# A change to a kernel

A Trainium2 kernel in raw Bass. Each change is traced through the code before it is run; then its result is given, and at the end why.

## The inputs

From the reference program:

~~~python
kernel_name = 'mk_adj_preln_d4_adj_r2_b9b0d0'
~~~

The reference program's inputs, by name, type and shape:

~~~text
x: float32 [8, 1024, 128]
adj: int32 [8, 1024, 1024]
L0_gnn_W: float32 [128, 128]
L0_gnn_b: float32 [128]
L0_gnn_a: float32 [64, 1]
L1_gnn_kernel_1: float32 [128, 128]
L1_gnn_bias_1: float32 [128]
L1_gnn_gamma_1: float32 [128]
L1_gnn_beta_1: float32 [128]
L1_gnn_kernel_2: float32 [128, 128]
L1_gnn_bias_2: float32 [128]
L1_gnn_gamma_2: float32 [128]
L1_gnn_beta_2: float32 [128]
L2_gnn_W1: float32 [8, 128, 32]
L2_gnn_a1: float32 [8, 64]
L2_gnn_W2: float32 [256, 128]
L2_gnn_a2: float32 [256]
L3_gnn_W: float32 [128, 128]
L3_gnn_a: float32 [256]
~~~

## The kernel

This version passes the check below. Parts that the changes do not touch are left out, as marked.

~~~python
from contextlib import ExitStack
import concourse.bass as bass
from concourse import mybir
ALU = mybir.AluOpType
ACT = mybir.ActivationFunctionType
AX = mybir.AxisListType
F32 = mybir.dt.float32
BF16 = mybir.dt.bfloat16
I32 = mybir.dt.int32
U8 = mybir.dt.uint8
P = 128
BANK = 512
LN_EPS = 1e-5
BN_EPS = 1e-3
SLOPE = 0.2
LIFT = 60.0
BIG = float(2 ** 60)
NT = 8
NG = 4
def gnn_stack(nc, x, adj, L0_W, L0_b, L0_a, k1, bias1, gamma1, beta1, k2, bias2, gamma2, beta2,
              W1, a1, W2, a2, L3_W, L3_a, out):
    B, N, F = x.shape
    NTL = N // P
    HALVES = N // BANK
    EDGES = [0, 3, 6, 8]
    assert F == P and NTL == 8 and HALVES == 2
    HB = B // 2
    class Layer:
        def __init__(self, name, H, D, K, act_tiles):
            self.name, self.H, self.D, self.K = name, H, D, K
            self.W = D + 1
            self.HD, self.NC = H * D, H * D + 2 * H
            self.wide = H == 1
            self.act_tiles = act_tiles
        def turn(self, b):
            return {LA: b + 0, LB: b + B, LC: 2 * b, LD: 2 * b + 1}[self]
        def head(self, b, h):
            return b * self.H + h + (B * LA.H if self is LB else 0)
    TA = (1, 2, 4, 5, 6, 7)
    LA = Layer("l0", 4, L0_W.shape[1] // 4, 1, TA)
    LB = Layer("l2a", W1.shape[0], W1.shape[2], 1, TA)
    LC = Layer("l2b", 1, W2.shape[1], W2.shape[0] // P, ())
    LD = Layer("l3", 1, L3_W.shape[1], 1, ())
    LAYERS = [LA, LB, LC, LD]
    HM, HWM = LB.H, LB.H * LB.W
    GC = 3 * P
    NGR = len(EDGES) - 1
    U0 = 3 * NGR * NTL
    SUMS = {"M0": range(0, 4), "M1": range(4, NTL)}
    NS = 3
    ORDER_A = (("T0", 0), ("S1", 0), ("M1", 0), ("K0", 0), ("Xz", 0), ("PG", -1), ("T1", 0), ("S2", 0), ("X0", 1),
               ("K1", 0), ("T2", 0), ("PC", -1), ("S3", 0), ("X1", 1), ("K2", 0), ("T3", 0), ("nA", 1), ("Pz", -1),
               ("XT", 1), ("K3", 0), ("nF", 0), ("nB", 1), ("PA", 0), ("nC", 1), ("nm", 1), ("nD", 1), ("nE", 1),
               ("S0", 1), ("PN", 0), ("M0", 1), ("PB", 0))
    ORDER_B = (("By", 1), ("Ba", 0), ("Bl", 0), ("Bg", -1))
    ORDER_C = (("T0", 0), ("CA", -1), ("CB", -1), ("S1", 0), ("CC", -1), ("M1", 0), ("Cm", -1), ("K0", 0), ("T1", 0),
               ("CD", -1), ("S2", 0), ("K1", 0), ("T2", 0), ("CE", -1), ("S3", 0), ("K2", 0), ("c0", -1), ("T3", 0),
               ("C0", -1), ("S4", 0), ("K3", 0), ("c1", -1), ("T4", 0), ("C1", -1), ("S5", 0), ("K4", 0), ("c2", -1),
               ("T5", 0), ("C2", -1), ("S6", 0), ("K5", 0), ("T6", 0), ("S7", 0), ("CF", -1), ("DA", -1), ("nX", 0),
               ("nL", 1), ("T7", 0), ("K6", 0), ("K7", 0), ("nF", 0), ("DN", -1), ("DB", -1), ("nG", 0), ("ny", 1),
               ("DC", -1),
               ("Dm", -1), ("DD", -1), ("nA", 1), ("DE", -1), ("nN", 1), ("d0", -1), ("D0", -1), ("d1", -1),
               ("D1", -1), ("d2", -1), ("nB", 1), ("nC", 1), ("nm", 1), ("D2", -1), ("nD", 1), ("nE", 1), ("ML", 1),
               ("S0", 1), ("M0", 1), ("DF", -1))
    def walk(eng, order, piece):
        def iteration(b):
            for name, off in order:
                if 0 <= b + off < B:
                    piece(name, b + off, (b + off) % 2)
        iteration(-1)
        iteration(0)
        with eng.Fori(0, HB - 1) as i:
            for name, off in order:
                piece(name, i * 2 + (1 + off), 1 ^ (off & 1))
            for name, off in order:
                piece(name, i * 2 + (2 + off), off & 1)
        iteration(B - 1)
        iteration(B)
    x_t = x.rearrange("b (t p) f -> b p t f", p=P)
    out_t = out.rearrange("b (t p) f -> b p t f", p=P)
    x1_dram = nc.dram_tensor("x1_scratch", (B, P, NTL, F), F32, kind="Internal").ap()
    y1_dram = nc.dram_tensor("y1_scratch", (B, P, N), F32, kind="Internal").ap()
    y2_dram = nc.dram_tensor("y2_scratch", (B, P, N), F32, kind="Internal").ap()
    mask_dram = nc.dram_tensor("mask_scratch", (B, P, NTL, N), BF16, kind="Internal").ap()
    f1_dram = {L: nc.dram_tensor(f"f1_{L.name}", (B, L.H, N), F32, kind="Internal").ap() for L in LAYERS}
    with ExitStack() as ctx:
        def sb(name, shape, dt=F32):
            return ctx.enter_context(nc.sbuf_tensor(name, shape, dt))
        def sem(name):
            return ctx.enter_context(nc.semaphore(name))
        maskbuf = sb("maskbuf", [P, 2, NTL, N], BF16)
        tu = sb("tu", [P, NTL, N], BF16)
        TG = sb("TG", [P, NT + NG, N], BF16)
        T, G = TG[:, 0:NT], TG[:, NT:NT + NG]
        F1N = sb("F1N", [P, 2, N])
        F1W = sb("F1W", [P, 1, N])
        XpN = sb("XpN", [P, NTL * 6 * HWM], BF16)
        XpW = sb("XpW", [P, NTL * 6 * LD.W], BF16)
        scratch = sb("scratch", [P, NTL * HWM])
        hfN = sb("hfN", [P, NTL * HWM])
        hfW = sb("hfW", [P, NTL * LD.W])
        oN = sb("oN", [P, NTL * LB.HD])
        oW = sb("oW", [P, NTL * LD.HD])
        xcN, xsN, xnN, xcW, xnW = (sb(n, [P, NTL, F]) for n in ("xcN", "xsN", "xnN", "xcW", "xnW"))
        uN = sb("uN", [P, NTL * LB.W])
        uW = sb("uW", [P, NTL * LD.W])
        twf = tu[:, :, :].rearrange("p s n -> p (s n)")
        TW = twf[:, 0:NTL * GC].rearrange("p (s n) -> p s n", n=GC)
        UW = twf[:, NTL * GC:2 * NTL * GC].rearrange("p (s n) -> p s n", n=GC)
        xrN = TG[:, :, :].rearrange("p s n -> p (s n)").bitcast(F32)
        xrW = twf.bitcast(F32)
        adj_nat = (maskbuf[:, 1], tu)
        stage = XpN[:, 6 * NTL * LA.H * LA.W:].bitcast(I32)[:, 0:NS * N].rearrange("p (s n) -> p s n", s=NS)
        parts = (XpN[:, 0:3 * N].rearrange("p (t k f) -> p t k f", k=3, f=F),
                 XpW[:, 0:3 * N].rearrange("p (t k f) -> p t k f", k=3, f=F))
        identF = sb("identF", [P, P])
        identB = sb("identB", [P, P], BF16)
        ones = sb("ones", [P, P])
        cmean = sb("cmean", [P, P])
        wcat = {L: sb(f"wcat_{L.name}", [P, L.K, L.NC]) for L in LAYERS}
        bcat = sb("bcat", [P, LA.NC])
        k1s, k2s = sb("k1s", [P, P]), sb("k2s", [P, P])
        cols = sb("cols", [P, 8])
        mhalf, lneps = sb("mhalf", [P, NTL]), sb("lneps", [P, NTL])
        pad = sb("pad", [P, 1])
        outdeg, indeg, rin, empty = (sb(n, [P, NTL]) for n in ("outdeg", "indeg", "rin", "empty"))
        empty_all = sb("empty_all", [P, B, NTL])
        rin_all = sb("rin_all", [P, B, NTL])
        bst = [sb(f"bst{n}", [P, B * HALVES, 6]) for n in range(2)]
        bmv, bsc = sb("bmv", [P, 2, 2]), sb("bsc", [P, 2, 4])
        ps = ctx.enter_context(nc.psum_tensor("ps", [P, 8, BANK], F32))
        class Stream:
            def __init__(self, c, bank, H, **named):
                self.c, self.bank = c, bank
                self.t = dict(named)
                self.t.update({n: sb(f"{n}{c}", [P, H, NTL]) for n in ("g2", "nf2", "nbf2", "cpos", "crow")})
                self.t.update({n: sb(f"{n}{c}", [P, NTL]) for n in ("nm", "vpe", "rstd", "nmr")})
                self.t.update(ff=sb(f"ff{c}", [P, 2 * H, NTL]), bb=sb(f"bb{c}", [P, 2, H, NTL]),
                              st=sb(f"st{c}", [P, NTL, 6]), mv=sb(f"mv{c}", [P, NTL, 2]), mx=sb(f"mx{c}", [P, 1]),
                              diag=sb(f"diag{c}", [P, 2 * H]), m2=sb(f"m2{c}", [P, 2 * H]),
                              den=sb(f"den{c}", [P, 2, NTL]), empty=sb(f"empty{c}", [P, NTL]),
                              meanb=sb(f"meanb{c}", [P, LB.H * LB.W if c == "N" else LD.W]))
                self.s = {n: sem(f"{n}_{c}") for n in (
                    "proj_ps", "f", "hf", "frow_ps", "frow", "frow_out", "f1_0", "mean_ps", "mean", "mx", "diag",
                    "m2_ps", "m2", "g2", "c0", "c1", "expo", "xf", "xhi", "xr", "xmid", "xlo", "fin", "emin",
                    "eexp", "elu", "t", "t_used", "cmb", "free", "hT_ps", "hinT",
                    "stats", "moments", "nmr1", "pow", "rstd", "xn")}
                self.s.update({n: sem(n) for n in (("f1_1", "g", "ms_ps", "ms") if c == "N" else ("u",))})
        SN = Stream("N", 0, LB.H, hf=hfN, o=oN, u=uN, Xp=XpN, xr=xrN, xn=xnN)
        SW = Stream("W", 4, 1, hf=hfW, o=oW, u=uW, Xp=XpW, xr=xrW, xn=xnW)
        for L in LAYERS:
            L.S = SW if L.wide else SN
        atmp = uW[:, 0:512]
        abc = {LA: scratch[:, 1024:1088], LB: scratch[:, 0:512], LC: scratch[:, 512:768], LD: scratch[:, 768:1024]}
        q = {n: sem(n) for n in (
            "w_in", "sp_waits", "cst", "wprod", "wred", "adj_in0", "adj_in1", "adj_in2", "adj_cvt", "mT_ps", "mT",
            "mask_out", "mask_in", "deg0", "deg", "x_in", "x1", "x1_out",
            "hi", "r1", "mid", "lo", "reg_ps", "reg",
            "regT_ps", "regT", "y1_ps", "y1", "y1s", "y1_out", "bag0", "bpow0", "bs0", "bt0", "bag1", "bpow1", "bs1",
            "bt1", "y1_in", "z", "G_ps", "Gf", "y2_ps", "y2", "y2s", "y2_out",
            "y2_in", "x1_in", "yn", "ynT_ps", "x2", "emp", "empW", "xsum", "x3", "out_x", "out")}
        block = ctx.enter_context(nc.Block())
        def hinT_of(L):
            if L.wide:
                return XpW[:, 0:2 * L.K * N].bitcast(F32)
            return scratch[:, L.H * L.W * NTL:][:, 0:N] if L is LA else scratch[:, 0:N]
        def frow_of(L):
            return uW[:, 0:N] if L.wide else hfN[:, L.H * L.W * NTL:][:, 0:N] if L is LA else scratch[:, N:2 * N]
        def ms_view(L):
            return scratch[:, 0:NTL * L.H * L.W].rearrange("p (t h w) -> p t h w", h=L.H, w=L.W)
        def hf_view(L):
            return L.S.t["hf"][:, 0:NTL * L.H * L.W].rearrange("p (t h w) -> p t h w", h=L.H, w=L.W)
        def o_view(L):
            return L.S.t["o"][:, 0:NTL * L.HD].rearrange("p (t h d) -> p t h d", h=L.H, d=L.D)
        def xp_view(L):
            return L.S.t["Xp"][:, 0:NTL * 6 * L.H * L.W].rearrange("p (t k h c w) -> p t k h c w", k=3, h=L.H, c=2,
                                                                 w=L.W)
        def xt_view(L, t):
            n = 2 * L.H * L.W
            return L.S.t["xr"][:, t * n:(t + 1) * n].rearrange("p (h c w) -> p h c w", c=2, w=L.W)
        def mask_of(L, par):
            return maskbuf[:, 0] if L is LA else maskbuf[:, par]
        def x_of(par):
            return (xcN, xsN)[par]
        def y1_buf(par):
            return hfN[:, par * N:(par + 1) * N]
        def norm_turn(L, b):
            return b + 0 if L is LA or L is None else b + B
        def ms_bank(it):
            return it if it < 4 else it % 2
        def ones_before(L, t):
            return sum(1 for a in L.act_tiles if a < t)
        def wide_of(name):
            return LC if name[0] in "Cc" else LD
        @block.sync
        def _(sp):
            for dst, src in (
                (wcat[LA][:, 0, 0:LA.HD], L0_W), (k1s[:, :], k1), (k2s[:, :], k2),
                (wcat[LB][:, 0, 0:LB.HD].rearrange("p (h d) -> p h d", h=LB.H), W1.rearrange("h f d -> f h d")),
                (wcat[LC][:, :, 0:LC.HD], W2.rearrange("(k p) n -> p k n", p=P)),
                (wcat[LD][:, 0, 0:LD.HD], L3_W),
                (bcat[:, 0:LA.HD], L0_b.rearrange("(a n) -> a n", a=1).to_broadcast((P, LA.HD))),
                (abc[LA], L0_a.rearrange("n a -> a n").to_broadcast((P, 64))),
                (abc[LB], a1.rearrange("(a h) n -> a (h n)", a=1).to_broadcast((P, 512))),
                (abc[LC], a2.rearrange("(a n) -> a n", a=1).to_broadcast((P, 256))),
# ... lines 206 to 210 left out
            def wait(s, value):
                sp.wait_ge(s, value)
                sp.sem_inc(q["sp_waits"], 1)
            def store_f_rows(L, b):
                s = L.S.s
                wait(s["frow"], L.turn(b) + 1)
                sp.dma_start(f1_dram[L][b], frow_of(L)[0:L.H, :]).then_inc(s["frow_out"], 16)
                wait(s["frow_out"], L.turn(b) * 16 + 16)
            def load_f1(L, b, h):
                s = L.S.s
                if L.wide:
                    wait(s["t"], L.turn(b) * (NGR * NTL) + NGR * NTL)
                    sp.dma_start(F1W[:, 0, :], f1_dram[L][b].to_broadcast((P, N))).then_inc(s["f1_0"], 16)
                else:
                    wait(s["t"], L.head(b, h) * NTL + NTL)
                    sp.dma_start(F1N[:, h % 2, :], f1_dram[L][b, h:h + 1, :].to_broadcast((P, N)))\
                        .then_inc(s[f"f1_{h % 2}"], 16)
            def piece_a(name, b, par):
# ... lines 229 to 235 left out
                elif name == "nC":
                    store_f_rows(LA, b)
                    load_f1(LA, b, 0)
                elif name[0] == "S" and int(name[1]) + 1 < LA.H:
                    load_f1(LA, b, int(name[1]) + 1)
                elif name == "XT":
                    wait(q["mT"], b * NTL + NTL)
# ... lines 243 to 249 left out
            def piece_b(name, b, par):
                if name == "By":
                    wait(q["y1_in"], b * 16 + 16)
                    wait(q["z"], b + 1)
                    sp.dma_start(y1_buf(par), y1_dram[b]).then_inc(q["y1_in"], 16)
                elif name == "Bl":
                    wait(q["y2s"], b * 2 + 2)
                    sp.dma_start(maskbuf[:, par], mask_dram[b]).then_inc(q["mask_in"], 16)
                    wait(q["mask_in"], b * 16 + 16)
                elif name == "Bg":
                    wait(q["y2"], 2 * b + 2)
                    sp.dma_start(y2_dram[b], hfW[:, 0:N]).then_inc(q["y2_out"], 16)
# ... lines 262 to 288 left out
        def pool_rstd(pool, S, turn):
            s, t = S.s, S.t
            pool.wait_ge(s["moments"], turn * NTL + NTL)
            nc.gpsimd.tensor_tensor(t["vpe"][:, :], t["mv"][:, :, 1], lneps[:, :], ALU.add).then_inc(s["nmr1"], 1)
            nc.gpsimd.tensor_scalar(t["nm"][:, :], t["mv"][:, :, 0], -1.0, None, ALU.mult).then_inc(s["nmr1"], 1)
            pool.wait_ge(s["nmr1"], turn * 2 + 2)
            nc.gpsimd.tensor_tensor(t["rstd"][:, :], t["vpe"][:, :], mhalf[:, :], ALU.pow).then_inc(s["pow"], 1)
            pool.wait_ge(s["pow"], turn + 1)
            nc.gpsimd.tensor_tensor(t["nmr"][:, :], t["nm"][:, :], t["rstd"][:, :], ALU.mult).then_inc(s["rstd"], 1)
        def pool_parts(pool, b, L):
            s = L.S.s
            for t in range(NTL):
                pool.wait_ge(s["xhi"], L.turn(b) * NTL + (t + 1))
                nc.gpsimd.tensor_tensor(xt_view(L, t), xt_view(L, t), xp_view(L)[:, t, 0], ALU.subtract)\
                    .then_inc(s["xr"], 1)
            if L is LC:
                for t in range(NTL):
                    pool.wait_ge(s["xmid"], L.turn(b) * NTL + (t + 1))
                    nc.gpsimd.tensor_tensor(xp_view(L)[:, t, 2], xt_view(L, t), xp_view(L)[:, t, 1],
                                            ALU.subtract).then_inc(s["xlo"], 1)
        def pool_complement(pool, b, par, L, g):
            s = L.S.s
            n = (EDGES[g + 1] - EDGES[g]) * P
            for jt in range(NTL):
                at = L.turn(b) * (NGR * NTL) + (g * NTL + jt + 1)
                pool.wait_ge(s["t"], at + NGR * NTL)
                pool.wait_ge(s["t_used"], at)
                nc.gpsimd.tensor_tensor(UW[:, jt, 0:n], mask_of(L, par)[:, jt, EDGES[g] * P:EDGES[g + 1] * P],
                                        TW[:, jt, 0:n], ALU.subtract).then_inc(s["u"], 1)
        @block.gpsimd
        def _(pool):
# ... lines 320 to 331 left out
            def piece_a(name, b, par):
                if name == "nA":
                    pool_rstd(pool, SN, norm_turn(LA, b))
                elif name == "nD":
                    pool_parts(pool, b, LA)
                elif name == "PA":
                    pool_rstd(pool, SW, norm_turn(None, b))
# ... lines 339 to 359 left out
        def act_normalise(act, S, turn, xc):
            s, xn, rstd, nmr = S.s, *(S.t[n] for n in ("xn", "rstd", "nmr"))
            act.wait_ge(s["rstd"], turn + 1)
            for t in range(NTL):
                nc.scalar.activation(xn[:, t, :], xc[:, t, :], ACT.Relu, scale=rstd[:, t:t + 1],
                                     bias=nmr[:, t:t + 1]).then_inc(s["xn"], 1)
        def act_b(act, b, L):
            s, bank = L.S.s, L.S.bank
            for k in range(L.K):
                for h in range(HALVES):
                    n = k * HALVES + h
                    act.wait_ge(s["hT_ps"], hT_before(L, b) + (n + 1))
                    if L is LC:
                        nc.scalar.activation(hinT_of(L)[:, n * BANK:(n + 1) * BANK], ps[:, hT_bank(L, n), :],
                                             ACT.Identity, bias=cols[:, 7:8]).then_inc(s["hinT"], 1)
                    else:
                        nc.scalar.activation(hinT_of(L)[:, n * BANK:(n + 1) * BANK], ps[:, hT_bank(L, n), :],
                                             ACT.Relu).then_inc(s["hinT"], 1)
        def hT_before(L, b):
            return HALVES * L.turn(b) if not L.wide else b * (HALVES * (LC.K + LD.K)) + (HALVES * LC.K if L is LD else 0)
        def hT_bank(L, n):
            return 4 + n if L.wide else 2 + n
        def act_c(act, b, L):
            s, t, H2 = L.S.s, L.S.t, 2 * L.H
            fb = 4 if L.wide else 2
            act.wait_ge(s["frow_ps"], HALVES * L.turn(b) + HALVES)
            nc.scalar.activation(frow_of(L)[0:H2, :].rearrange("p (a n) -> p a n", a=2), ps[0:H2, fb:fb + 2, :],
                                 ACT.Copy).then_inc(s["frow"], 1)
            act.wait_ge(s["mean_ps"], L.turn(b) + 1)
            nc.scalar.activation(t["meanb"][:, 0:L.H * L.W], ps[:, L.S.bank + (2 if L.wide else 0), 0:L.H * L.W],
                                 ACT.Copy).then_inc(s["mean"], 1)
        def act_m(act, b, L):
            s, t = L.S.s, L.S.t
            act.wait_ge(s["g2"], L.turn(b) + 1)
            nc.scalar.activation(t["bb"][:, 0, 0:L.H, :], t["g2"][:, 0:L.H, :], ACT.Exp, bias=cols[:, 6:7])\
                .then_inc(s["expo"], 1)
            nc.scalar.activation(t["bb"][:, 1, 0:L.H, :], t["g2"][:, 0:L.H, :], ACT.Exp, scale=SLOPE)\
                .then_inc(s["expo"], 1)
            act.wait_ge(s["c1"], L.turn(b) + 1)
            nc.scalar.activation(t["crow"][:, 0:L.H, :], t["cpos"][:, 0:L.H, :], ACT.Exp, scale=SLOPE - 1.0,
                                 bias=cols[:, 6:7]).then_inc(s["expo"], 1)
        def act_d(act, b, L):
            s = L.S.s
            for t in range(NTL):
                act.wait_ge(s["xf"], L.turn(b) * NTL + (t + 1))
                nc.scalar.activation(xp_view(L)[:, t, 0], xt_view(L, t), ACT.Copy).then_inc(s["xhi"], 1)
        def act_e(act, b, L):
            s = L.S.s
            for t in range(NTL):
                act.wait_ge(s["xr"], L.turn(b) * NTL + (t + 1))
                nc.scalar.activation(xp_view(L)[:, t, 1], xt_view(L, t), ACT.Copy).then_inc(s["xmid"], 1)
        def act_sums(act, b, L, tiles):
            s = L.S.s
            act.wait_ge(s["frow_out"], L.turn(b) * 16 + 16)
            for it in tiles:
                act.wait_ge(s["ms_ps"], L.turn(b) * NTL + (it + 1))
                nc.scalar.activation(ms_view(L)[:, it], ps[:, ms_bank(it), 0:L.H * L.W].rearrange(
                    "p (h w) -> p h w", h=L.H), ACT.Copy).then_inc(s["ms"], 1)
        def act_signs(act, b, L, h):
            s, na = L.S.s, len(L.act_tiles)
            act.wait_ge(s[f"f1_{h % 2}"], f1_count(L, b, h))
            if h == 0:
                act.wait_ge(s["xlo"], L.turn(b) * NTL + NTL)
            for n, jt in enumerate(L.act_tiles):
                c = (h % 2) * na + n
                back = (c - NG) % (2 * na)
                act.wait_ge(s["t"], L.head(b, h - h % 2) * NTL + (
                    2 * NTL + (back // na) * NTL + L.act_tiles[back % na] + 1 - (2 * NTL if c < NG else 0)))
                nc.scalar.activation(G[:, c % NG, :], F1N[:, h % 2, :], ACT.Relu, scale=-BIG,
                                     bias=L.S.t["nbf2"][:, h, jt:jt + 1]).then_inc(s["g"], 1)
        def f1_count(L, b, h):
            return (b * (L.H // 2) + (h // 2 + 1 + (B * LA.H // 2 if L is LB else 0))) * 16
        def elu_turn(L, b):
            return b + 0 if L is LB else L.turn(b)
        def act_elu(act, b, L):
            act.wait_ge(L.S.s["emin"], elu_turn(L, b) + 1)
            hf = L.S.t["hf"]
            nc.scalar.activation(hf[:, 0:NTL * L.HD], hf[:, 0:NTL * L.HD], ACT.Exp).then_inc(L.S.s["eexp"], 1)
        @block.scalar
        def _(act):
# ... lines 440 to 442 left out
            def n_piece(name, b, par, L):
# ... lines 444 to 451 left out
                elif name == "nE":
                    act_e(act, b, L)
                elif name in ("M0", "M1"):
                    act_sums(act, b, L, SUMS[name])
                elif name[0] == "S":
                    act_signs(act, b, L, int(name[1]))
            def piece_a(name, b, par):
                n_piece(name, b, par, LA)
                if name in ("X0", "X1"):
                    for t in range(*((0, 4) if name == "X0" else (4, NTL))):
                        k = t % NS
                        per = len(range(k, NTL, NS))
                        act.wait_ge(q[f"adj_in{k}"], b * (16 * per) + (16 * (t // NS) + 16))
                        nc.scalar.activation(adj_nat[par][:, t, :], stage[:, k, :], ACT.Copy,
                                             accum_out=outdeg[:, t:t + 1]).then_inc(q["adj_cvt"], 1)
                elif name == "XT":
                    act.wait_ge(q["mask_out"], b * 16 + 16)
                    for t in range(NTL):
                        act.wait_ge(q["mT_ps"], b * NTL + (t + 1))
                        nc.scalar.activation(maskbuf[:, 0, t, :], ps[:, 4 + t % 4, :].bitcast(BF16), ACT.Copy,
                                             accum_out=indeg[:, t:t + 1]).then_inc(q["mT"], 1)
                elif name == "PN":
                    act_normalise(act, SW, norm_turn(None, b), xcW)
                elif name == "PB":
                    act.wait_ge(SW.s["xn"], norm_turn(None, b) * NTL + NTL)
                    nc.scalar.activation(parts[1][:, :, 0, :], xnW[:, :, :], ACT.Relu).then_inc(q["hi"], 1)
# ... lines 478 to 514 left out
                    for h in range(HALVES):
                        act.wait_ge(q["y2_ps"], 2 * b + (h + 1))
                        nc.scalar.activation(hfW[:, h * BANK:(h + 1) * BANK], ps[:, 2 * par + h, :], ACT.Identity,
                                             bias=cols[:, 3:4]).then_inc(q["y2"], 1)
            def piece_c(name, b, par):
                if name == "ny":
                    act.wait_ge(q["y2_in"], b * 16 + 16)
                    xf = xnN[:, :, :].rearrange("p t f -> p (t f)")
                    nc.scalar.activation(xf, xf, ACT.Identity, scale=bsc[:, 1, 2:3], bias=bsc[:, 1, 3:4])\
                        .then_inc(q["yn"], 1)
                n_piece(name, b, par, LB)
                if name == "nN":
                    act_normalise(act, SN, norm_turn(LB, b), xcN)
                elif name == "DN":
                    act_normalise(act, SW, norm_turn(LD, b), xcW)
                elif name == "nG":
                    act_elu(act, b, LB)
                elif name in ("CB", "DB"):
                    act_b(act, b, wide_of(name))
                elif name in ("CC", "DC"):
                    act_c(act, b, wide_of(name))
                elif name in ("Cm", "Dm"):
                    act_m(act, b, wide_of(name))
                elif name in ("CD", "DD"):
                    act_d(act, b, wide_of(name))
                elif name in ("CE", "DE"):
                    act_e(act, b, wide_of(name))
                elif name in ("CF", "DF"):
                    act_elu(act, b, wide_of(name))
            walk(act, ORDER_A, piece_a)
            act.wait_ge(q["bt0"], 1)
            walk(act, ORDER_B, piece_b)
            act.wait_ge(q["bt1"], 1)
            walk(act, ORDER_C, piece_c)
        def dve_norm(dve, S, turn, xc):
            dve_stats(dve, S, turn, xc)
            dve_normalise(dve, S, turn, xc)
        def dve_stats(dve, S, turn, xc):
            s, st, mv = S.s, *(S.t[n] for n in ("st", "mv"))
            for t in range(NTL):
                nc.vector.bn_stats(st[:, t, :], xc[:, t, :]).then_inc(s["stats"], 1)
            dve.wait_ge(s["stats"], turn * NTL + NTL)
            nc.vector.memset(pad[:, :], 0.0)
            for t in range(NTL):
                nc.vector.bn_aggr(mv[:, t, :], st[:, t, :]).then_inc(s["moments"], 1)
        def dve_normalise(dve, S, turn, xc):
            s, xn, rstd, nmr = S.s, *(S.t[n] for n in ("xn", "rstd", "nmr"))
            dve.wait_ge(s["rstd"], turn + 1)
            for t in range(NTL):
                nc.vector.tensor_scalar(xn[:, t, :], xc[:, t, :], rstd[:, t:t + 1], nmr[:, t:t + 1],
                                        ALU.mult, ALU.add).then_inc(s["xn"], 1)
        def dve_b(dve, b, L):
            s, H, H2, bank, ff = L.S.s, L.H, 2 * L.H, L.S.bank, L.S.t["ff"]
            hv = hf_view(L)
            nc.vector.memset(hv[:, :, :, L.D:L.W], 1.0).then_inc(s["hf"], 1)
            for t in range(NTL):
                dve.wait_ge(s["proj_ps"], L.turn(b) * NTL + (t + 1))
                pj = ps[:, proj_bank(L, t), :]
                src = pj[:, 0:L.HD].rearrange("p (h d) -> p h d", h=H)
                if L is LA:
                    nc.vector.tensor_tensor(ff[:, 0:H2, t], pj[:, L.HD:L.NC], bcat[:, L.HD:L.NC], ALU.add)\
                        .then_inc(s["f"], 1)
                    nc.vector.tensor_tensor(hv[:, t, :, 0:L.D], src,
                                            bcat[:, 0:L.HD].rearrange("p (h d) -> p h d", h=H), ALU.add)\
                        .then_inc(s["hf"], 1)
                else:
                    nc.vector.tensor_copy(ff[:, 0:H2, t], pj[:, L.HD:L.NC]).then_inc(s["f"], 1)
                    nc.vector.tensor_copy(hv[:, t, :, 0:L.D], src).then_inc(s["hf"], 1)
        def proj_bank(L, t):
            return (6 if L.wide else 0) + t % 2
        def dve_c(dve, b, L):
            s, H, H2 = L.S.s, L.H, 2 * L.H
            mx, diag = L.S.t["mx"], L.S.t["diag"]
            dve.wait_ge(s["frow"], L.turn(b) + 1)
            nc.vector.tensor_reduce(mx[0:H2, :], frow_of(L)[0:H2, :], axis=AX.X, op=ALU.max).then_inc(s["mx"], 1)
            dve.wait_ge(s["mx"], L.turn(b) + 1)
            nc.vector.tensor_scalar(diag[0:H2, 0:H2], identF[0:H2, 0:H2], mx[0:H2, :], None, ALU.mult)\
                .then_inc(s["diag"], 1)
        def dve_m(dve, b, L):
            s, H, H2 = L.S.s, L.H, 2 * L.H
            m2, g2, cpos, nf2, nbf2, ff = (L.S.t[n] for n in ("m2", "g2", "cpos", "nf2", "nbf2", "ff"))
            dve.wait_ge(s["m2_ps"], L.turn(b) + 1)
            nc.vector.tensor_copy(m2[:, 0:H], ps[:, 7 if L.wide else 1, H:H2]).then_inc(s["m2"], 1)
            dve.wait_ge(s["m2"], L.turn(b) + 1)
            m2v = m2[:, 0:H].unsqueeze(2).to_broadcast((P, H, NTL))
            nc.vector.tensor_tensor(g2[:, 0:H, :], ff[:, H:H2, :], m2v, ALU.subtract).then_inc(s["g2"], 1)
            nc.vector.tensor_tensor(cpos[:, 0:H, :], ff[:, 0:H, :], m2v, ALU.add).then_inc(s["c0"], 1)
            nc.vector.tensor_scalar(nf2[:, 0:H, :], ff[:, H:H2, :], -1.0, None, ALU.mult).then_inc(s["c0"], 1)
            nc.vector.tensor_scalar(nbf2[:, 0:H, :], ff[:, H:H2, :], -BIG, None, ALU.mult).then_inc(s["c0"], 1)
            dve.wait_ge(s["c0"], 3 * L.turn(b) + 3)
            nc.vector.tensor_scalar(cpos[:, 0:H, :], cpos[:, 0:H, :], 0.0, None, ALU.max).then_inc(s["c1"], 1)
        def dve_d(dve, b, L):
            s, H, bb, hv = L.S.s, L.H, L.S.t["bb"], hf_view(L)
            dve.wait_ge(s["expo"], 3 * L.turn(b) + 3)
            dve.wait_ge(s["hf"], L.turn(b) * (NTL + 1) + (NTL + 1))
            for t in range(NTL):
                nc.vector.tensor_tensor(
                    xt_view(L, t), hv[:, t].unsqueeze(2).to_broadcast((P, H, 2, L.W)),
                    bb[:, :, 0:H, t].rearrange("p c h -> p h c").unsqueeze(3).to_broadcast((P, H, 2, L.W)),
                    ALU.mult).then_inc(s["xf"], 1)
        def dve_e(dve, b, L):
            s = L.S.s
            for t in range(NTL):
                dve.wait_ge(s["xmid"], L.turn(b) * NTL + (t + 1))
                nc.vector.tensor_tensor(xp_view(L)[:, t, 2], xt_view(L, t), xp_view(L)[:, t, 1], ALU.subtract)\
                    .then_inc(s["xlo"], 1)
        def dve_divide(dve, L, h, src, step):
            s, den, empty = L.S.s, L.S.t["den"], L.S.t["empty"]
            nc.vector.tensor_tensor(den[:, 0, :], src[:, :, L.D], empty[:, :], ALU.add).then_inc(s["cmb"], 1)
            dve.wait_ge(s["cmb"], step + 1)
            nc.vector.reciprocal(den[:, 1, :], den[:, 0, :]).then_inc(s["cmb"], 1)
            dve.wait_ge(s["cmb"], step + 2)
            nc.vector.tensor_tensor(o_view(L)[:, :, h, :], src[:, :, 0:L.D],
                                    den[:, 1, :].unsqueeze(2).to_broadcast((P, NTL, L.D)), ALU.mult)\
                .then_inc(s["cmb"], 1)
        def dve_combine(dve, b, L, h):
            s, u, k = L.S.s, L.S.t["u"], 1 - h % 2
            head = L.head(b, h)
            step = head * 6 + 1
            dve.wait_ge(s["t_used"], head * NTL + (NT + NTL))
            dve.wait_ge(s["ms"], L.turn(b) * NTL + NTL)
            acc = ps[:, 2 * k:2 * k + 2, 0:4 * 2 * L.W].rearrange("p a (t c w) -> p a t c w", c=2, w=L.W)
            uv = u[:, 0:NTL * L.W].rearrange("p (a t w) -> p a t w", a=2, w=L.W)
            ut = u[:, 0:NTL * L.W].rearrange("p (t w) -> p t w", w=L.W)
            dve.wait_ge(s["cmb"], step)
            for a in range(2):
                nc.vector.tensor_tensor(uv[:, a], ms_view(L)[:, 4 * a:4 * a + 4, h, :], acc[:, a, :, 1, :],
                                        ALU.subtract).then_inc(s["cmb"], 1)
            dve.wait_ge(s["cmb"], step + 2)
            nc.vector.tensor_tensor(ut, ut, L.S.t["crow"][:, h, :].unsqueeze(2).to_broadcast((P, NTL, L.W)), ALU.mult)\
                .then_inc(s["cmb"], 1)
            dve.wait_ge(s["cmb"], step + 3)
            nc.vector.tensor_tensor(uv, uv, acc[:, :, :, 0, :], ALU.add).then_inc(s["free"], 1)
            dve.wait_ge(s["free"], head + 3)
            dve_divide(dve, L, h, ut, step + 3)
        def dve_thresholds(dve, b, par, L, h):
            s, na, k = L.S.s, len(L.act_tiles), h % 2
            head, mask = L.head(b, h), mask_of(L, par)
            dve.wait_ge(s[f"f1_{k}"], f1_count(L, b, h))
            if h == 0:
                dve.wait_ge(s["xlo"], L.turn(b) * NTL + NTL)
            for jt in range(NTL):
                dve.wait_ge(s["t_used"], head * NTL + (jt + 1))
                if jt in L.act_tiles:
                    n = ones_before(L, jt)
                    dve.wait_ge(s["g"], head * na + (n + 1))
                    nc.vector.tensor_tensor(T[:, jt % NT, :], mask[:, jt, :], G[:, (k * na + n) % NG, :], ALU.is_gt)\
                        .then_inc(s["t"], 1)
                else:
                    nc.vector.scalar_tensor_tensor(
                        out=T[:, jt % NT, :], in0=F1N[:, k, :], scalar=L.S.t["nf2"][:, h, jt:jt + 1],
                        in1=mask[:, jt, :], op0=ALU.is_gt, op1=ALU.mult).then_inc(s["t"], 1)
        def dve_group(dve, b, par, L, g):
            s = L.S.s
            n = (EDGES[g + 1] - EDGES[g]) * P
            mask = mask_of(L, par)
            at = slice(EDGES[g] * P, EDGES[g + 1] * P)
            if g == 0:
                dve.wait_ge(s["f1_0"], L.turn(b) * 16 + 16)
                dve.wait_ge(s["c0"], 3 * L.turn(b) + 3)
                dve.wait_ge(s["xlo"], L.turn(b) * NTL + NTL)
            for jt in range(NTL):
                dve.wait_ge(s["t_used"], L.turn(b) * (NGR * NTL) + (g * NTL + jt + 1))
                nc.vector.scalar_tensor_tensor(
                    out=TW[:, jt, 0:n], in0=F1W[:, 0, at], scalar=L.S.t["nf2"][:, 0, jt:jt + 1],
                    in1=mask[:, jt, at], op0=ALU.is_gt, op1=ALU.mult).then_inc(s["t"], 1)
        def dve_combine_group(dve, b, L, g):
            s = L.S.s
            lo, hi = EDGES[g], EDGES[g + 1]
            n, bank = hi - lo, 4 + 2 * (g % 2)
            ut = uW[:, :].rearrange("p (t w) -> p t w", w=L.W)[:, lo:hi]
            tv, uv = (ps[:, bank + c, 0:n * L.W].rearrange("p (t w) -> p t w", w=L.W) for c in range(2))
            dve.wait_ge(s["t_used"], L.turn(b) * (NGR * NTL) + ((g + 1) * NTL + NTL))
            nc.vector.tensor_tensor(ut, uv, L.S.t["crow"][:, 0, lo:hi].unsqueeze(2).to_broadcast((P, n, L.W)),
                                    ALU.mult).then_inc(s["cmb"], 1)
            dve.wait_ge(s["cmb"], L.turn(b) * 6 + (g + 1))
            nc.vector.tensor_tensor(ut, ut, tv, ALU.add).then_inc(s["free"], 1)
        def dve_mean(dve, b, L):
            s, empty = L.S.s, L.S.t["empty"]
            dve.wait_ge(s["cmb"], L.turn(b) * 6 + 6 if L.wide else L.head(b, 0) * 6 + (6 * L.H + 1))
            dve.wait_ge(s["mean"], L.turn(b) + 1)
            mvw = L.S.t["meanb"][:, 0:L.H * L.W].rearrange("p (h w) -> p h w", w=L.W)[:, :, 0:L.D]
            for t in range(NTL):
                nc.vector.scalar_tensor_tensor(out=o_view(L)[:, t], in0=mvw, scalar=empty[:, t:t + 1],
                                               in1=o_view(L)[:, t], op0=ALU.mult, op1=ALU.add).then_inc(s["fin"], 1)
            dve.wait_ge(s["fin"], L.turn(b) * NTL + NTL)
        def dve_min(dve, b, L):
            s, n, o, hf = L.S.s, NTL * L.HD, L.S.t["o"], L.S.t["hf"]
            nc.vector.tensor_scalar(hf[:, 0:n], o[:, 0:n], 0.0, None, ALU.min).then_inc(s["emin"], 1)
        def dve_elu(dve, b, L):
            s, n, o, hf = L.S.s, NTL * L.HD, L.S.t["o"], L.S.t["hf"]
            dve.wait_ge(s["eexp"], elu_turn(L, b) + 1)
            nc.vector.scalar_tensor_tensor(out=o[:, 0:n], in0=o[:, 0:n], scalar=0.0, in1=hf[:, 0:n],
                                           op0=ALU.max, op1=ALU.add).then_inc(s["elu"], 1)
            dve.wait_ge(s["elu"], elu_turn(L, b) + 1)
        @block.vector
        def _(dve):
            for s, n in ((SN.s["t"], 2 * NTL), (SN.s["t_used"], NT), (SN.s["free"], 2), (SN.s["cmb"], 1),
                         (SW.s["t"], NGR * NTL), (SW.s["u"], U0), (SW.s["t_used"], NTL), (SW.s["free"], 2),
                         (q["mask_out"], 16), (q["y1_out"], 16), (q["y2_out"], 16), (q["x1_out"], 16), (q["y2s"], 4),
                         (q["xsum"], 1), (q["x3"], 2), (q["out"], 16), (q["out_x"], 1), (q["y1s"], 2), (q["y1_in"], 16)):
                dve.sem_inc(s, n)
            wr = [0, 0]
            dve.wait_ge(q["w_in"], 17 * 16)
            def fold(dst, w, vec, H, D):
                av = atmp[:, 0:H * D].rearrange("p (h d) -> p h d", h=H)
                nc.vector.tensor_tensor(av, w, vec, ALU.mult).then_inc(q["wprod"], 1)
                wr[0] += 1
                dve.wait_ge(q["wprod"], wr[0])
                nc.vector.tensor_reduce(dst, av, axis=AX.X, op=ALU.add).then_inc(q["wred"], 1)
                wr[1] += 1
                dve.wait_ge(q["wred"], wr[1])
            for L in LAYERS:
                if L is LB:
                    av = abc[L].rearrange("p (h c d) -> p h c d", c=2, d=L.D)
                    vec = [av[:, :, c, :] for c in range(2)]
                else:
                    av = abc[L].rearrange("p (a c d) -> p a c d", a=1, c=2)
                    vec = [av[:, :, c, :].to_broadcast((P, L.H, L.D)) for c in range(2)]
                for c in range(2):
                    at = slice(L.HD + c * L.H, L.HD + (c + 1) * L.H)
                    for kk in range(L.K):
                        fold(wcat[L][:, kk, at], wcat[L][:, kk, 0:L.HD].rearrange("p (h d) -> p h d", h=L.H),
                             vec[c], L.H, L.D)
                    if L is LA:
                        fold(bcat[:, at], bcat[:, 0:L.HD].rearrange("p (h d) -> p h d", h=L.H), vec[c], L.H, L.D)
            dve.wait_ge(q["cst"], 9)
            def batchnorm(n):
                dve.wait_ge(q[f"y{n + 1}s"], B * HALVES + (2, 4)[n])
                nc.vector.bn_aggr(bmv[:, n, :], bst[n][:, :, :].rearrange("p a s -> p (a s)")).then_inc(q[f"bag{n}"], 1)
                dve.wait_ge(q[f"bag{n}"], 1)
                nc.vector.tensor_scalar(bsc[:, n, 0:1], bmv[:, n, 1:2], BN_EPS, None, ALU.add).then_inc(q[f"bag{n}"], 1)
                dve.wait_ge(q[f"bpow{n}"], 1)
                nc.vector.tensor_tensor(bsc[:, n, 2:3], bsc[:, n, 1:2], cols[:, 3 * n + 1:3 * n + 2], ALU.mult)\
                    .then_inc(q[f"bs{n}"], 1)
                dve.wait_ge(q[f"bs{n}"], 1)
                nc.vector.tensor_tensor(bsc[:, n, 1:2], bsc[:, n, 2:3], bmv[:, n, 0:1], ALU.mult)\
                    .then_inc(q[f"bs{n}"], 1)
                dve.wait_ge(q[f"bs{n}"], 2)
                nc.vector.tensor_tensor(bsc[:, n, 3:4], cols[:, 3 * n + 2:3 * n + 3], bsc[:, n, 1:2], ALU.subtract)\
                    .then_inc(q[f"bt{n}"], 1)
            def n_piece(name, b, par, L):
                if name == "nB":
                    dve_b(dve, b, L)
                elif name == "nC":
                    dve_c(dve, b, L)
                elif name == "nm":
                    dve_m(dve, b, L)
                elif name == "nD":
                    dve_d(dve, b, L)
                elif name == "nE":
                    dve_e(dve, b, L)
                elif name[0] == "S":
                    dve_thresholds(dve, b, par, L, int(name[1]))
                elif name[0] == "K":
                    dve_combine(dve, b, L, int(name[1]))
            flat = "p (t f) -> p t f"
            def piece_a(name, b, par):
                n_piece(name, b, par, LA)
                if name == "nA":
                    dve.wait_ge(q["x_in"], b * 16 + 16)
                    dve_norm(dve, SN, norm_turn(LA, b), x_of(par))
                elif name == "nC":
                    dve.wait_ge(q["mT"], b * NTL + NTL)
                    nc.vector.tensor_scalar(SN.t["empty"][:, :], outdeg[:, :], 0.0, None, ALU.is_equal)\
                        .then_inc(q["deg0"], 1)
                    nc.vector.tensor_scalar(rin[:, :], indeg[:, :], 1.0, None, ALU.max).then_inc(q["deg0"], 1)
                    dve.wait_ge(q["deg0"], 2 * b + 2)
                    nc.vector.tensor_copy(empty_all[:, b, :], SN.t["empty"][:, :]).then_inc(q["deg"], 1)
                    nc.vector.reciprocal(rin_all[:, b, :], rin[:, :]).then_inc(q["deg"], 1)
                elif name == "nF":
                    dve_mean(dve, b, LA)
                    dve.wait_ge(q["x1_out"], b * 16 + 16)
                    nc.vector.tensor_tensor(xcW[:, :, :], x_of(par)[:, :, :], oN[:, 0:N].rearrange(flat, f=F), ALU.add)\
                        .then_inc(q["x1"], 1)
                elif name == "PA":
                    dve.wait_ge(q["x1"], b + 1)
                    dve_stats(dve, SW, norm_turn(None, b), xcW)
                elif name == "PB":
                    r1 = oW[:, :].rearrange(flat, f=F)
                    dve.wait_ge(q["hi"], b + 1)
                    nc.vector.scalar_tensor_tensor(out=r1, in0=xnW[:, :, :], scalar=0.0, in1=parts[1][:, :, 0, :],
                                                   op0=ALU.max, op1=ALU.subtract).then_inc(q["r1"], 1)
                    dve.wait_ge(q["mid"], b + 1)
                    nc.vector.tensor_tensor(parts[1][:, :, 2, :], r1, parts[1][:, :, 1, :], ALU.subtract)\
                        .then_inc(q["lo"], 1)
                elif name == "PC":
                    for h in range(HALVES):
                        dve.wait_ge(q["y1"], 2 * b + (h + 1))
                        nc.vector.bn_stats(bst[0][:, b * HALVES + h, :], hfW[:, h * BANK:(h + 1) * BANK])\
                            .then_inc(q["y1s"], 1)
# ... lines 806 to 820 left out
            def piece_c(name, b, par):
# ... lines 822 to 830 left out
                if name == "K0":
                    dve.wait_ge(q["emp"], b + 1)
                elif name == "S0":
                    dve.wait_ge(q["mask_in"], b * 16 + (16 * B + 16))
                n_piece(name, b, par, LB)
# ... lines 836 to 861 left out
                if name in ("CF", "DF"):
                    L = wide_of(name)
# ... lines 864 to 870 left out
                    ov = oW[:, :].rearrange(flat, f=F)
                    if L is LC:
                        dve.wait_ge(q["out"], b * 16 + 16)
                        nc.vector.scalar_tensor_tensor(out=xcW[:, :, :], in0=ov, scalar=-1.0, in1=xsN[:, :, :],
# ... lines 875 to 884 left out
        def free_banks(pe, b, L):
            pe.wait_ge(L.S.s["free"], (L.turn(b) * NGR if L.wide else L.head(b, 0)) + 2)
        def pe_b(pe, b, L):
            s, ff, xn = L.S.s, L.S.t["ff"], L.S.t["xn"]
            free_banks(pe, b, L)
            for k in range(L.K):
                for t in range(NTL):
                    if L is LC:
                        if k == 0 and t == 0:
                            pe.wait_ge(SN.s["elu"], b + 1)
# ... lines 895 to 926 left out
        def pe_m(pe, b, L):
            s, H2, mb = L.S.s, 2 * L.H, 6 if L.wide else 0
            pe.wait_ge(s["diag"], L.turn(b) + 1)
            nc.tensor.matmul(ps[:, mb + 1, 0:H2], ones[0:H2, :], L.S.t["diag"][0:H2, 0:H2], start=True, stop=True)\
                .then_inc(s["m2_ps"], 1)
# ... lines 932 to 946 left out
        def pe_head(pe, b, L, h):
            s, xv, k = L.S.s, xp_view(L), 1 - h % 2
            head = L.head(b, h)
            pe.wait_ge(s["free"], head + 1)
            if h < 2:
                pe.wait_ge(s["ms"], L.turn(b) * NTL + (NTL if h else 4))
            for jt in range(NTL):
                pe.wait_ge(s["t"], head * NTL + (2 * NTL + jt + 1))
                for it in range(NTL):
                    for part in range(3):
# ... lines 957 to 983 left out
        def _(pe):
            pe.wait_ge(q["cst"], 9)
            pe.wait_ge(q["wred"], 12)
            def n_piece(name, b, par, L):
                if name == "nB":
                    pe_b(pe, b, L)
                elif name == "nC":
                    pe_c(pe, b, L)
                elif name == "nm":
                    pe_m(pe, b, L)
                elif name in ("M0", "M1"):
                    pe_sums(pe, b, par, L, SUMS[name])
                elif name[0] == "T":
                    pe_head(pe, b, L, int(name[1]))
            def piece_a(name, b, par):
                n_piece(name, b, par, LA)
                if name == "XT":
                    pe.wait_ge(q["adj_cvt"], b * NTL + (NTL + NS))
# ... lines 1002 to 1052 left out
            def piece_c(name, b, par):
                if name == "ny":
                    pe.wait_ge(q["yn"], b + 1)
                    pe.wait_ge(SN.s["free"], LB.head(b, 0) + 1)
                    for t in range(NTL):
                        tr = nc.tensor.transpose(ps[:, 2 + t // 4, (t % 4) * P:(t % 4 + 1) * P],
                                                 xnN[:, t, :], identF[:, :])
                        if t % 4 == 3:
                            tr.then_inc(q["ynT_ps"], 1)
                if name == "M0":
                    pe.wait_ge(q["mask_in"], b * 16 + (16 * B + 16))
                n_piece(name, b, par, LB)
# ... lines 1065 to 1075 left out
_INS = ['x', 'adj', 'L0_gnn_W', 'L0_gnn_b', 'L0_gnn_a', 'L1_gnn_kernel_1', 'L1_gnn_bias_1', 'L1_gnn_gamma_1',
        'L1_gnn_beta_1', 'L1_gnn_kernel_2', 'L1_gnn_bias_2', 'L1_gnn_gamma_2', 'L1_gnn_beta_2', 'L2_gnn_W1',
        'L2_gnn_a1', 'L2_gnn_W2', 'L2_gnn_a2', 'L3_gnn_W', 'L3_gnn_a']
def kernel(**inputs):
# ... lines 1080 to 1085 left out
    for name in _INS:
        a = _np.ascontiguousarray(inputs[name])
        arrays[f"in_{name}"] = a
        args.append(nc.dram_tensor(f"in_{name}", a.shape, _mybir.dt.from_np(a.dtype), kind="ExternalInput").ap())
    x = inputs["x"]
    o = nc.dram_tensor("out", tuple(x.shape), _mybir.dt.float32, kind="ExternalOutput").ap()
# ... lines 1092 to 1095 left out
~~~

## The check

Each version is built for the chip and then run in the instruction-level simulator with its race detector on. The run must end, and the outputs must be finite and agree with the reference within bounds. A version can fail by a data race, a semaphore race, a deadlock, NaN or inf, wrong values, a read of memory that it has not written, or a refusal by the build. The simulator fills memory that was never written with NaN and refuses most reads of bytes that still belong to an earlier tile.

## Change 1, to the kernel above

~~~diff
--- before.py
+++ after.py
@@ -36,9 +36,8 @@
             return {LA: b + 0, LB: b + B, LC: 2 * b, LD: 2 * b + 1}[self]
         def head(self, b, h):
             return b * self.H + h + (B * LA.H if self is LB else 0)
-    TA = (1, 2, 4, 5, 6, 7)
-    LA = Layer("l0", 4, L0_W.shape[1] // 4, 1, TA)
-    LB = Layer("l2a", W1.shape[0], W1.shape[2], 1, TA)
+    LA = Layer("l0", 4, L0_W.shape[1] // 4, 1, (1, 3, 5, 7))
+    LB = Layer("l2a", W1.shape[0], W1.shape[2], 1, (1, 2, 4, 5, 6, 7))
     LC = Layer("l2b", 1, W2.shape[1], W2.shape[0] // P, ())
     LD = Layer("l3", 1, L3_W.shape[1], 1, ())
     LAYERS = [LA, LB, LC, LD]
@@ -51,7 +50,7 @@
     ORDER_A = (("T0", 0), ("S1", 0), ("M1", 0), ("K0", 0), ("Xz", 0), ("PG", -1), ("T1", 0), ("S2", 0), ("X0", 1),
                ("K1", 0), ("T2", 0), ("PC", -1), ("S3", 0), ("X1", 1), ("K2", 0), ("T3", 0), ("nA", 1), ("Pz", -1),
                ("XT", 1), ("K3", 0), ("nF", 0), ("nB", 1), ("PA", 0), ("nC", 1), ("nm", 1), ("nD", 1), ("nE", 1),
-               ("S0", 1), ("PN", 0), ("M0", 1), ("PB", 0))
+               ("S0", 1), ("M0", 1), ("PN", 0), ("PB", 0))
     ORDER_B = (("By", 1), ("Ba", 0), ("Bl", 0), ("Bg", -1))
     ORDER_C = (("T0", 0), ("CA", -1), ("CB", -1), ("S1", 0), ("CC", -1), ("M1", 0), ("Cm", -1), ("K0", 0), ("T1", 0),
                ("CD", -1), ("S2", 0), ("K1", 0), ("T2", 0), ("CE", -1), ("S3", 0), ("K2", 0), ("c0", -1), ("T3", 0),
~~~

### Trace

1. The diff, hunk by hunk.
   - Hunk 1 removes `TA`. LA's `act_tiles` becomes (1, 3, 5, 7), while LB keeps (1, 2, 4, 5, 6, 7). It touches the `G` slots, `F1N`, `T`, and the semaphores `g` and `t` of stream N, through `act_signs`, `dve_thresholds` and `ones_before`.
   - Hunk 2 swaps ("PN", 0) and ("M0", 1) in `ORDER_A`. It touches the ACT order of `xnW`/`xcW` work against `ms_view` in scratch and banks 0 to 3.

2. Are LA's `G` slots still protected with na = 4?
   - Even h: c = n, and back = (n-4) % 8 = n+4. The wait is t >= head*8 + 16 + 8 + tile + 1 - 16 = head*8 + 8 + tile + 1.
   - DVE seeds `t` with 16, so head-1's tile is finished at exactly (head-1)*8 + 16 + tile + 1, the same number. At head 0, tile 7 the wait is 16, met by the seed.
   - Odd h: c = 4+n and back = n, giving (head-1)*8 + 16 + tile + 1, again the previous head's use of slot n.
   - DVE reads `G[:, (k * na + n) % NG, :]` = slot n, the one ACT wrote. LA's slots agree.

3. Does the split of tiles lose an operand inside LA?
   - Tile 3 now uses `nbf2[:, h, 3:4]`, and tiles 2, 4 and 6 use `nf2`. `dve_m` writes both for all tiles, and the h == 0 wait on `xlo` follows the chain that waits `c0`.
   - Reloading `F1N` waits on `t` at head*8 + 8, which is head-2's tile 7. Tile 7 is an act tile, so its `t` follows the last `g`, hence ACT's last read of that row buffer. Closed.

4. What does DVE wait for on `g` in LA? The line is `dve.wait_ge(s["g"], head * na + (n + 1))`.
   - Head 0 asks for 1 to 4, and ACT supplies four increments.
   - A middle head, 5, asks for 21 to 24; five earlier heads gave 20.
   - The last LA head, 4B-1, asks for 16B-3 to 16B. LA ends with `g` = 16B.

5. Does LB continue from the same count? LA and LB both have `L.S = SN`, so `s["g"]` is one semaphore. It is not in the printed seeding list at the start of the vector block.
   - `LB.head(0, 0)` = B*LA.H = 4B, and LB's na is 6.
   - At jt = 0, not an act tile, DVE does its scalar_tensor_tensor and `t` goes up. At jt = 1 it asks for g >= 4B*6 + 1 = 24B + 1.
   - Before the change LA gave 6 per head, 24B in all, and the number fitted. Now 16B is there, so 8B + 1 increments are missing.

6. Can ACT run ahead and supply them? In LB's S0, h = 0:
   - n = 0 to 3: back = 8 to 11, so tiles 4, 5, 6, 7 of the previous head. The waits reach at most 4B*8 + 8 + 8 = 32B + 16. LA's 4B heads of eight plus the seed give `t` = 32B + 16, so all four pass. `g` becomes 16B + 4.
   - n = 4: c = 4, back = 0, `act_tiles[0]` = 1, wait t >= 32B + 16 + 1 + 1 = 32B + 18.
   - DVE has given 32B + 17, through jt = 0. The next `t` is jt = 1, which waits for g >= 24B + 1.
   - ACT holds at `g` = 16B + 4 and waits for that `t`. Since 8B + 1 exceeds 4 for every B, neither moves. No printed line outside `act_signs` increments `g`.

7. Can the swapped order stop or race in pass A first?
   - ACT's M0 waits `frow_out` and `ms_ps`; PN waits SW `rstd`, which follows DVE's PA stats and Pool's PA, both earlier than M0 in the order. DVE has no printed PN branch, and its PB waits `hi`, after ACT's PN.
   - M0 writes `scratch` through `ms_view`; PN reads `xcW` and writes `xnW`, separate tensors. PE's sums are printed only as a call, so its inner waits are left out; nothing printed makes M0 of b+1 depend on PN of b.
   - `xcW` is rewritten by DVE's next nF, after DVE's PB waited for `hi`, which ACT issues after waiting for `xn`. Closed.

8. Do the `G` slots at the LA to LB border collide? LB's slots 0 to 3 wait for tiles 4, 5, 6, 7, while LA last used them for tiles 1, 3, 5, 7. Each wait is at least as late, so no overwrite precedes the stop.

9. Weighing: pass A and pass B should run through, with LA's own counts consistent. The third walk's first S0, for LB at b = 0, stops on every schedule, with DVE waiting for 24B + 1 and ACT waiting for `t` 32B + 18. Everything behind them should then hang too. The forecast is a deadlock.

Verdict before the run: it deadlocks (chance of passing: 2 in 100).

### Result

The version deadlocked.

~~~text
DeadlockException: Deadlock detected!
simulate(): machine quiescent with 20 timeline(s) still parked — deadlock:
  core 0 I-1382: parked on SemWait { wait: SyncWait { sync_type: semaphore, id: 133, ant_name: Some("moments_N"), wait_mode: sem_ge_imm, wait_value: Some(80), wait_reg: None }, receive_overhead_ns: 35 }
  core 0 I-17811: parked on SemWait { wait: SyncWait { sync_type: semaphore, id: 141, ant_name: Some("ms"), wait_mode: sem_ge_imm, wait_value: Some(68), wait_reg: None }, receive_overhead_ns: 12 }
  core 0 I-4126: parked on SemWait { wait: SyncWait { sync_type: semaphore, id: 126, ant_name: Some("t_N"), wait_mode: sem_ge_imm, wait_value: Some(274), wait_reg: None }, receive_overhead_ns: 8 }
[cut]
~~~

## Trying a fix

Steps 5 and 6 found it. With B = 8, `t_N` 274 is 32B + 18, ACT's wait. `ms` 68 fits PE's `pe_head` wait behind it, and `moments_N` 80 fits Pool's at b = 1. The message is cut before any `g` wait. LB's count must start at LA's 16B.

~~~diff
--- before.py
+++ after.py
@@ -657,5 +657,6 @@
                 if jt in L.act_tiles:
                     n = ones_before(L, jt)
-                    dve.wait_ge(s["g"], head * na + (n + 1))
+                    before = B * LA.H * len(LA.act_tiles) if L is LB else 0
+                    dve.wait_ge(s["g"], b * (L.H * na) + (h * na + n + 1 + before))
                     nc.vector.tensor_tensor(T[:, jt % NT, :], mask[:, jt, :], G[:, (k * na + n) % NG, :], ALU.is_gt)\
                         .then_inc(s["t"], 1)
~~~

LA's numbers stay as they were. LB's first `g` wait becomes 16B + 1, which ACT's first four increments reach, so `t` moves to 32B + 18 and ACT's fifth tile follows. Later LB heads add six each on both sides. The border slots are covered by equal or later tiles. The swapped `M0` and `PN` did not stop pass A; a race there or a left-out use of `g` is the remaining risk, and a small one. Chance of passing: 93 in 100.

The patched version passed the check.

The run confirms that LB's wait now fits the increments LA gives; it was not run on a chip. The patch cures the fault by correcting a count. It adds no order beyond the one increment each tile needs and gives up no part of the change. The swap of `PN` and `M0` ran only together with the new tiles, so no run tested it alone. No other printed wait on `g` needs mending.

## Why change 1 failed

A wait for at least a count passes only if the increments that can come before it reach its number. A number above the increments up to and including the item's own still guards the item, but the run stops when the producer needs the waiter to move before it can give the rest. This follows from the code, where LA and LB share `g` and LB's number was 8B too high. Before the change the common `TA` protected the line: with equal counts per head, `head * na` gave the true total across both layers. A chip would hang too, because its engines meet only through semaphores.

The trace in hindsight. Steps 4 to 6 decided it, and they hold: LA's final count, the larger number that DVE asks for, and ACT's stop after four more increments.

The failing run already shows that pass A ends and LB begins, so the swap of `PN` and `M0` does not stop pass A. Step 7 left PE's sums open because their waits are not printed; the patched version keeps the swap and passes. It also keeps the slot arithmetic of steps 2 and 8 as it was.

To carry over. When two layers share a counting semaphore and one layer's increments per head change, recompute the later layer's starting offset from what the earlier layer really gave, not from the later layer's own rate.
